# A change to a kernel

A Trainium2 kernel in raw Bass. Each change is traced through the code before it is run; then its result is given, and at the end why.

## The inputs

From the reference program:

~~~python
kernel_name = 'mk_pixart_resid_d1_seqx_r4_c5c29e'
~~~

The reference program's inputs, by name, type and shape:

~~~text
x: float32 [8, 256, 512]
ctx_2048: float32 [8, 256, 512]
itok_B_779_1933: int32 [8]
L0_ffn_gate_w: float32 [512, 8]
L0_ffn_w1: float32 [8, 512, 2048]
L0_ffn_b1: float32 [8, 2048]
L0_ffn_w2: float32 [8, 2048, 512]
L0_ffn_b2: float32 [8, 512]
L0_ffn_wd: float32 [8, 512, 32]
L0_ffn_wu: float32 [8, 32, 512]
L0_ffn_sw1: float32 [512, 2048]
L0_ffn_sb1: float32 [2048]
L0_ffn_sw2: float32 [2048, 512]
L0_ffn_sb2: float32 [512]
L0_ffn_swd: float32 [512, 32]
L0_ffn_swu: float32 [32, 512]
~~~

## The kernel

This version passes the check below. Parts that the changes do not touch are left out, as marked.

~~~python
from contextlib import ExitStack
import concourse.bass as bass
from concourse import mybir
import numpy as np
F32 = mybir.dt.float32
BF16 = mybir.dt.bfloat16
I32 = mybir.dt.int32
ALU = mybir.AluOpType
ACT = mybir.ActivationFunctionType
X_AXIS = mybir.AxisListType.X
P = 128
B, C, L = 8, 256, 512
T, D = B * C, L
HEADS, HD = 8, 32
GROUPS = T // P
GH = P // HD
QT = L // P
UNITS = GH * QT
SCALE = 1.0 / (64 ** 0.5 * float(np.log(20)))
EPS = 1e-5
E, TOPK, RANK = 8, 2, 32
F = 4 * D
CAP = int(T * 1.25 / E)
SLOTS = TOPK * CAP
CH = SLOTS // P
KB, FB = D // P, F // P
PASS = 256
GPP = PASS // P
PASSES = GROUPS // GPP
DROPPED = 1 << 14
WIDE = RANK * 3
NX, NS = 4, 4
NPH = 8
NST = 3
WINDOWS = GROUPS // 2
EARLY = 8
EARLY_GROUPS = GROUPS - 2
HP = P // TOPK
def over(stream):
    return next(stream, "over") == "over"
def work_order():
    plan = []
    def add(*unit):
        plan.append(unit)
    def prepare(g):
        for name, gaps in (("stats", 1), ("aggr", 1), ("rstd", 4), ("norm", 1), ("x_hi", 1), ("x_lo", 1), ("c_lo", 1), ("bounce", 1)):
            add(name, g)
            for _ in range(gaps):
                yield
    def value_step(n):
        g, t = divmod(n, QT)
        for k in range(2):
            add("values", g, t, k)
            yield
    def finish(g):
        for q in range(QT):
            add("den", g, q)
            yield
        add("attn", g)
        yield
        add("resid", g)
        yield
        for name, gaps in (("stats2", 1), ("aggr2", 1), ("rstd2", 4), ("norm2", 1), ("x2_hi", 1), ("x2_lo", 1)):
            add(name, g)
            for _ in range(gaps):
                yield
    def tokens(g):
        add("turn", g)
        for _ in range(3):
            yield
        add("gate", g)
        yield
        add("xt_lo", g)
        yield
        add("logit", g)
    def max_rows(g):
        add("rows", g)
        for h in range(GH):
            yield
            add("row", g, h)
    def shared_weights():
        add("w_load", 0)
        add("w_load", 1)
        yield
        for k in range(8):
            add("w_split", k)
            if k + 2 < 8:
                add("w_load", k + 2)
            yield
        add("wd", E)
        add("wu", E)
        yield
    def shared_up(p):
        add("rank", p)
        yield
        for fb in range(FB):
            add("up", p, fb)
            yield
    def shared_down(p):
        for c in range(GPP):
            for fb in range(FB):
                add("down", p, c, fb)
                yield
            yield
            add("y", p, c)
    def route(part):
        for k in range(33 if part == 0 else 21):
            add("route", part, k)
            yield
        for _ in range(12 if part == 0 else 2):
            yield
        add("place", part)
        for k in range(10):
            add("slot", part, k)
            yield
    def scatter(first, last):
        for g in range(first, last):
            for k in range(TOPK):
                add("scatter", g, k)
                yield
    def one_of(streams):
        while streams and over(streams[0]):
            streams.pop(0)
    def scores_and_up(w):
        values = [value_step((2 * w - 1) * QT + QT - 1)] if w else []
        side = [finish(2 * w - 1)] if w else []
        for k, g in enumerate((2 * w, 2 * w + 1)):
            turned = [tokens(g - 2)] if w else []
            if g < GROUPS:
                add("turn_v", g)
            for i in range(EARLY if w and k == 0 and g < GROUPS else 0, UNITS):
                if g < GROUPS:
                    add("score", g, i)
                if values:
                    one_of(values)
                    one_of(values)
                else:
                    one_of(side)
                if w < 2 and i % 8 == 3:
                    next(weights, None)
                if i >= 12 or (k and not side):
                    one_of(turned)
                if k == 0 and i == 15 and g + 2 < GROUPS:
                    add("load", g + 2)
                if k == 1 and g < GROUPS:
                    if i == 0:
                        add("parts", g - 1)
                    if i == 4:
                        for _ in max_rows(g - 1):
                            pass
                if k and i == 11:
                    while side:
                        one_of(side)
                    if g + 2 < GROUPS:
                        add("load", g + 2)
                if i % 2:
                    yield
            while turned:
                one_of(turned)
        if g < GROUPS:
            add("parts", g)
    def exponentials_and_down(w):
        for k, g in enumerate((2 * w, 2 * w + 1)):
            if k == 1:
                side = [finish(g - 1)]
                if w == WINDOWS - 1:
                    side.append(early)
            elif w < WINDOWS - 1:
                side = [prepare(n) for n in (g + 2, g + 3)]
            else:
                add("start_routing")
                side = []
            values = []
            rows = max_rows(g + 1)
            for i in range(UNITS):
                add("exp", g, i)
                if k == 0 and i >= 4:
                    next(rows, None)
                if i >= 4 * k:
                    for _ in range(3 if k and i < 6 else 2):
                        one_of(side)
                if g == GROUPS - 2:
                    next(early)
                    next(early)
                if k == 1 and i >= UNITS - EARLY and g + 1 < GROUPS:
                    add("score", g + 1, i - (UNITS - EARLY))
                yield
                if i % GH == 1 and (i > GH or k == 1):
                    values = [value_step(g * QT + i // GH - 1)]
                if i % GH in (1, 3):
                    one_of(values)
            while side:
                one_of(side)
    def together(main, other, ratio):
        owed = 0.0
        for _ in main:
            owed += ratio
            while owed >= 1:
                owed -= 1
                next(other, None)
        for _ in other:
            pass
    def beside(*streams):
        streams = list(streams)
        while streams:
            streams = [s for s in streams if not over(s)]
            yield
    add("load", 0)
    add("load", 1)
    weights = shared_weights()
    add("small")
    for g in range(2):
        for _ in prepare(g):
            pass
        if g == 0:
            next(weights)
    add("fills")
    early = route(0)
    for w in range(WINDOWS):
        p = w - 2
        if p == 0:
            for _ in weights:
                pass
        together(scores_and_up(w), shared_up(p) if p >= 0 else iter(()), 22 / 12)
        together(exponentials_and_down(w), shared_down(p) if p >= 0 else iter(()), 1)
    together(scores_and_up(WINDOWS), beside(shared_up(6), scatter(0, EARLY_GROUPS)), 1)
    together(shared_down(6), route(1), 2)
    for _ in scatter(EARLY_GROUPS, GROUPS):
        pass
    def turn_slots(e):
        for c in range(CH):
            add("turn_x", e, c)
            for _ in range(6 if e else 4):
                yield
    def first_weights():
        add("wd", 0)
        for q in range(4):
            for _ in range(6):
                yield
            add("e_split", q)
    add("experts")
    add("gather", 0)
    for _ in shared_up(7):
        pass
    turning = turn_slots(0)
    for i, _ in enumerate(beside(shared_down(7), first_weights())):
        if i >= 8:
            next(turning, None)
    for _ in turning:
# ... lines 250 to 255 left out
        for fb in range(FB):
# ... lines 257 to 271 left out
        for _ in turning:
# ... lines 273 to 276 left out
def build(nc, x, ctx_in, itok, gate_w, w1, b1, w2, b2, wd, wu, sw1, sb1, sw2, sb2, swd, swu, out):
    stack = ExitStack()
    with stack:
        def sb(name, shape, dt):
            return stack.enter_context(nc.sbuf_tensor(name, shape, dt))
        def sem(name):
            return stack.enter_context(nc.semaphore(name))
        mm, tr = nc.tensor.matmul, nc.tensor.transpose
        dv, ac, gp = nc.vector, nc.scalar, nc.gpsimd
        x_rows = x.rearrange("b c l -> (b c) l")
        ctx_rows = ctx_in.rearrange("b c l -> (b c) l")
        parts_dram = nc.dram_tensor("split_parts", [2, 4, P, L], BF16, kind="Internal").ap()
        xn_rows = nc.dram_tensor("normed_rows", [T + P, 2 * D], BF16, kind="Internal").ap()
        table = nc.dram_tensor("slot_table", [E * SLOTS, 2], I32, kind="Internal").ap()
# ... lines 291 to 303 left out
        before = sb("before", [P, P], BF16)
# ... lines 305 to 307 left out
        b1rows, b1cols = sb("b1rows", [P, P], F32), sb("b1cols", [P, E * FB], F32)
        sb1rows, sb1cols = sb("sb1rows", [FB, P], F32), sb("sb1cols", [P, FB], F32)
# ... lines 310 to 318 left out
        def at(name, shape, dt, size):
            n = size
            for s in shape[1:]:
                n *= s
            t = nc.alloc_sbuf_tensor_at(name, shape, dt, offset=offset[0])
            offset[0] += n + (-n) % 64
            if offset[0] > limit:
                raise ValueError(f"{name} ends at {offset[0]}, {limit} is the limit")
            return t
# ... lines 328 to 334 left out
        QS = [at(f"QS{i}", [P, GH, L], BF16, 2) for i in range(NS)]
        KS = [at(f"KS{i}", [P, GH, L], BF16, 2) for i in range(NS)]
        VT = [at(f"VT{i}", [P, L], F32, 4) for i in range(2)]
        shh, shl = (hidden[:, k * FB * PASS:(k + 1) * FB * PASS].rearrange("p (f n) -> p f n", n=PASS) for k in range(2))
        hstage = [hidden[:, k * FB * PASS:(k + 1) * FB * PASS].bitcast(F32) for k in range(2)]
        prob = [hidden[:, 2 * FB * PASS + 2 * i * L:][:, 0:2 * L].bitcast(F32) for i in range(NPH)]
        split = [hidden[:, 2 * FB * PASS + (2 * NPH + 4 * i) * L:][:, 0:4 * L].rearrange("p (n l) -> p n l", l=L) for i in range(2)]
        rowmax = [at(f"rowmax{i}", [P, UNITS], F32, 4) for i in range(2)]
        MS = at("MS", [P, UNITS, HD], BF16, 2)
# ... lines 344 to 351 left out
        scales = at("scales", [P, B], F32, 4)
# ... lines 353 to 357 left out
        earlier = at("earlier", [P, GROUPS, TOPK * E], BF16, 2)
# ... lines 359 to 378 left out
        PB = stack.enter_context(nc.psum_tensor("banks", [P, 8, 512], F32))
        def bank(i):
            return PB[:, i, :]
# ... lines 382 to 384 left out
        s_fills = sem("s_fills")
        s_scale = sem("s_scale")
        s_b2 = sem("s_b2")
        s_bias, s_biasc = sem("s_bias"), sem("s_biasc")
# ... lines 389 to 391 left out
        s_eps, s_rstd, s_eps2, s_rstd2 = (sem(n) for n in ("s_eps", "s_rstd", "s_eps2", "s_rstd2"))
        s_xlo, s_clo, s_khi = sem("s_xlo"), sem("s_clo"), sem("s_khi")
        s_parts = sem("s_parts")
        s_stack = [sem(f"s_stack{i}") for i in range(NS)]
        s_vt, s_vtc = sem("s_vt"), sem("s_vtc")
        s_score, s_max, s_ms, s_rows, s_row = (sem(n) for n in ("s_score", "s_max", "s_ms", "s_rows", "s_row"))
        s_st, s_exp = sem("s_st"), sem("s_exp")
        s_pv, s_den, s_attn, s_out = (sem(n) for n in ("s_pv", "s_den", "s_attn", "s_out"))
# ... lines 400 to 402 left out
        s_x2t, s_x2tc, s_gate, s_logit, s_xt = (sem(n) for n in ("s_x2t", "s_x2tc", "s_gate", "s_logit", "s_xt"))
# ... lines 404 to 409 left out
        s_whi, s_wlo, s_wlog = sem("s_whi"), sem("s_wlo"), sem("s_wlog")
# ... lines 411 to 415 left out
        s_scatter, s_table, s_gather = sem("s_scatter"), sem("s_table"), sem("s_gather")
        s_et, s_etc = sem("s_et"), sem("s_etc")
        s_ytc, s_yt = sem("s_ytc"), sem("s_yt")
        CONSTANTS, FILLS = 9, NS + 3
# ... lines 420 to 424 left out
        score_bank, score_before, in_bank = {}, {}, {}
        for unit in plan:
            if unit[0] in ("score", "exp"):
# ... lines 428 to 433 left out
                else:
                    b = (0, 6, 1, 7)[i % 4] if w < 2 else i % 2
# ... lines 436 to 443 left out
        def up_no(p, fb):
            return p * FB + fb + 1
        def e_up_no(e, fb):
            return PASSES * FB + e * FB + fb + 1
        def down_no(p, c):
            return p * GPP + c + 1
        def e_down_no(e, d):
            return GROUPS + e * KB + d + 1
        def e_y_no(e, c):
            return GROUPS + e * CH + c + 1
        def yst_before(n, r):
            return 16 * ((n - r + 2) // 3)
        def low_no(e):
            return PASSES + e + 1
        def split_no(j):
            return 8 + j + 1
        def sync_program(sp):
            dma = nc.sync.dma_start
            for unit in plan:
# ... lines 463 to 482 left out
                elif kind == "bounce":
                    g = unit[1]
                    s = g % NS
                    if g >= NS:
                        sp.wait_ge(s_st, UNITS * (g - NS + 1))
                    sp.wait_ge(s_xlo, g + 1)
                    sp.wait_ge(s_clo, g + 1)
                    sp.wait_ge(s_khi, g + 1)
                    if g >= 2:
                        sp.wait_ge(s_stack[(g - 2) % NS], 96 * ((g - 2) // NS + 1))
                    dma(parts_dram[g % 2].rearrange("a p c -> p a c"), split[g % 2][:, :, :]).then_inc(s_parts, 16)
                    sp.wait_ge(s_parts, 16 * (g + 1))
                    for dst, parts in ((QS[s], (0, 1, 0)), (KS[s], (2, 2, 3))):
                        for k, which in enumerate(parts):
                            dma(dst[HD * k:HD * k + HD, :, :],
                                parts_dram[g % 2, which].rearrange("(h p) c -> p h c", p=HD)).then_inc(s_stack[s], 16)
                elif kind == "w_load":
                    n = unit[1]
                    if n >= 2:
                        sp.wait_ge(s_whi, n - 1)
                        sp.wait_ge(s_wlog, n - 1)
                    w, q = (sw1, n) if n < 4 else (sw2, n - 4)
                    src = (w.rearrange("(k p) f -> p k f", p=P)[:, :, q * 512:q * 512 + 512] if n < 4
                           else w.rearrange("(k p) d -> p k d", p=P)[:, q * 4:q * 4 + 4, :])
                    dma(hstage[n % 2].rearrange("p (a w) -> p a w", w=512), src).then_inc(s_hstage[n % 2], 16)
                elif kind == "wd":
                    e = unit[1]
# ... lines 510 to 569 left out
        def pool_program(pool):
# ... lines 571 to 586 left out
            for unit in plan:
# ... lines 588 to 592 left out
                elif kind == "rstd2":
                    g = unit[1]
                    pool.wait_ge(s_eps2, g + 1)
                    gp.tensor_tensor(mv[:, 1, 3:4], mv[:, 1, 2:3], half[:, :], ALU.pow).then_inc(s_rstd2, 1)
                elif kind == "fills":
                    pool.wait_ge(s_rstd, 2)
                    for i in range(NS):
                        gp.memset(KS[i][96:P, :, :], 1.0).then_inc(s_fills, 1)
                        pool.wait_ge(s_fills, i + 1)
                    gp.memset(wus[96:P, :], 0.0).then_inc(s_fills, 1)
                    pool.wait_ge(s_fills, NS + 1)
                    for i in range(2):
                        gp.memset(low[i][96:P, :], 1.0).then_inc(s_fills, 1)
                        pool.wait_ge(s_fills, NS + 2 + i)
                elif kind == "w_split":
# ... lines 608 to 610 left out
                    cols = (slice(None), slice(q * 512, q * 512 + 512)) if n < 4 else (slice(q * 4, q * 4 + 4), slice(None))
                    pool.wait_ge(s_whi, n + 1)
                    gp.tensor_tensor(dst_lo[:, cols[0], cols[1]], hstage[n % 2].rearrange("p (a w) -> p a w", w=512),
                                     dst_hi[:, cols[0], cols[1]], ALU.subtract).then_inc(s_wlog, 1)
                elif kind == "y":
                    _, p, c = unit
                    g = p * GPP + c
                    pool.wait_ge(s_y, g + 1)
                    pool.wait_ge(s_x1st[g % NX], 16 * (g // NX + 1))
                    gp.dma_start(out[P * g:P * g + P, :], yout[g % 3][:, :], accum_op=ALU.add).then_inc(s_yst[g % 3], 16)
# ... lines 621 to 666 left out
        def act_program(act):
            act.wait_ge(s_pool, CONSTANTS)
            for unit in plan:
                kind = unit[0]
                if kind == "x_hi":
                    g = unit[1]
                    if g >= 2:
                        act.wait_ge(s_stack[(g - 2) % NS], 96 * ((g - 2) // NS + 1))
                    act.wait_ge(s_c[g % 2], 16 * (g // 2 + 1))
                    ac.activation(split[g % 2][:, 2, :], cin[g % 2][:, :], ACT.Copy).then_inc(s_khi, 1)
                elif kind == "fills":
                    act.wait_ge(s_scale, 1)
                    ac.activation(scales[:, :], scale_f[:, :], ACT.Ln).then_inc(s_act, 1)
                    act.wait_ge(s_scale, 2)
                elif kind == "turn_v":
                    g = unit[1]
                    act.wait_ge(s_vt, g + 1)
                    if g >= 2:
                        act.wait_ge(s_pv, QT * (g - 1))
                    if g == 0:
                        act.wait_ge(s_biasc, 2)
# ... lines 688 to 694 left out
                elif kind == "exp":
# ... lines 696 to 698 left out
                    if n >= NPH:
                        act.wait_ge(s_pv, (n - NPH) // GH + 1)
                    ac.activation(prob[n % NPH], bank(score_bank[unit]), ACT.Exp,
                                  scale=scales[:, g // 2:g // 2 + 1]).then_inc(s_exp, 1)
                elif kind == "turn":
                    g = unit[1]
# ... lines 705 to 722 left out
                elif kind == "up":
# ... lines 724 to 726 left out
                    if p == 0 and fb == 0:
                        act.wait_ge(s_wlog, 8)
# ... lines 729 to 746 left out
                elif kind == "route" and unit[2] == 2:
                    part = unit[1]
                    gs = slice(0, EARLY_GROUPS) if part == 0 else slice(EARLY_GROUPS, GROUPS)
                    act.wait_ge(s_rsub, part + 1)
                    ac.activation(probs[:, gs, :], probs[:, gs, :], ACT.Exp).then_inc(s_rexp, 1)
                elif kind == "experts":
                    act.wait_ge(s_pv, GROUPS * QT)
                    act.wait_ge(s_logit, GROUPS)
                    act.wait_ge(s_xt, GROUPS)
                    act.wait_ge(s_scatter, 16 * GROUPS * TOPK)
# ... lines 757 to 808 left out
        def half_of(ap, j=None):
            if j is None:
                return ap[:, 0:CAP].rearrange("p (c r) -> p c r", r=HP)
            return ap.rearrange("p (c r) -> p c r", r=P)[:, :, j * HP:j * HP + HP]
        def by_half(ap):
            return ap.rearrange("p (c j r) -> p j c r", j=TOPK, r=HP)
        E_TURN = [(4, 5)] + [(6, 7)] * (E - 1)
        def pair_no(kind, e, k):
            return e * (1 + FB + KB) + {"e_rank": 0, "e_up": 1, "e_down": 1 + FB}[kind] + k
        def pair(kind, e, k):
            return pair_no(kind, e, k) % 2 * 2
        def dve_program(dve):
            dve.wait_ge(s_pool, CONSTANTS)
            chain = 0
            def link(issued):
                nonlocal chain
                issued.then_inc(s_dve, 1)
                chain += 1
            for unit in plan:
# ... lines 828 to 849 left out
                elif kind == "x_hi":
                    g = unit[1]
                    if g >= 2:
                        dve.wait_ge(s_stack[(g - 2) % NS], 96 * ((g - 2) // NS + 1))
                    dve.wait_ge(s_dve, chain)
                    link(dv.tensor_copy(split[g % 2][:, 0, :], xn[:, :]))
                elif kind == "x_lo":
# ... lines 857 to 859 left out
                elif kind == "c_lo":
                    g = unit[1]
                    dve.wait_ge(s_khi, g + 1)
                    dve.wait_ge(s_c[g % 2], 16 * (g // 2 + 1))
                    dv.tensor_tensor(split[g % 2][:, 3, :], cin[g % 2][:, :], split[g % 2][:, 2, :], ALU.subtract).then_inc(s_clo, 1)
                elif kind == "fills":
                    dve.wait_ge(s_small, 96)
                    dv.tensor_copy(scale_f[:, :], scale_i[:, :]).then_inc(s_scale, 1)
                    dve.wait_ge(s_act, 1)
                    dv.tensor_scalar(scales[:, :], scales[:, :], SCALE, None, ALU.mult).then_inc(s_scale, 1)
                    link(dv.tensor_copy(b2parts[:, 0, :], b2f[:, :]))
                    dve.wait_ge(s_dve, chain)
                    link(dv.tensor_tensor(b2f[:, :], b2f[:, :], b2parts[:, 0, :], ALU.subtract))
                    dve.wait_ge(s_dve, chain)
                    link(dv.tensor_copy(b2parts[:, 1, :], b2f[:, :]))
                    dve.wait_ge(s_dve, chain)
                    dv.tensor_tensor(b2parts[:, 2, :], b2f[:, :], b2parts[:, 1, :], ALU.subtract).then_inc(s_b2, 1)
                    dve.wait_ge(s_bias, 1)
                    dv.tensor_copy(b1cols[:, :], bank(5)[:, 0:P]).then_inc(s_biasc, 1)
                    dv.tensor_copy(sb1cols[:, :], bank(5)[:, P:P + FB]).then_inc(s_biasc, 1)
                    dve.wait_ge(s_fills, FILLS)
                elif kind == "score":
                    _, g, i = unit
                    dve.wait_ge(s_score, nth[unit])
                    dv.reduce_max(rowmax[g % 2][:, i:i + 1], bank(score_bank[unit]), X_AXIS).then_inc(s_max, 1)
                elif kind == "parts":
                    g = unit[1]
# ... lines 887 to 977 left out
                elif kind == "up":
# ... lines 979 to 981 left out
                    if p < PASSES - 1:
                        if n == 0:
                            dve.wait_ge(s_wlog, 8)
# ... lines 985 to 1001 left out
                elif kind == "e_split":
# ... lines 1003 to 1005 left out
                    lo, hi = ((w1l[:, :, q * 512:q * 512 + 512], w1h[:, :, q * 512:q * 512 + 512]) if q < 4
                              else (w2l[:, (q - 4) * 4:(q - 4) * 4 + 4, :], w2h[:, (q - 4) * 4:(q - 4) * 4 + 4, :]))
                    dv.tensor_tensor(lo, stage[j % NST][:, :].rearrange("p (a w) -> p a w", w=512), hi, ALU.subtract).then_inc(s_wlo, 1)
                elif kind == "experts":
                    dve.wait_ge(s_pv, GROUPS * QT)
                    dve.wait_ge(s_scatter, 16 * GROUPS * TOPK)
# ... lines 1012 to 1016 left out
                    def wide(ap):
                        return ap[:, gs].unsqueeze(2).to_broadcast([P, n, E])
                    def over_groups(ap):
                        return ap.unsqueeze(1).to_broadcast([P, n, E])
# ... lines 1021 to 1104 left out
        def pe_program(pe):
            pe.wait_ge(s_pool, CONSTANTS)
            count_regs = [nc.tensor.alloc_register(f"count{k}") for k in range(TOPK * E)]
            def slot_cols(e, j):
                return nc.tensor.shape_register(4 * (e % 2) + j)
            def bank_cols(e, j):
                return nc.tensor.shape_register(4 * (e % 2) + 2 + j)
            def shared_bank(unit):
                n = shared_turn[unit]
                if n < 2:
                    pe.wait_ge(s_exp, 4 * UNITS)
                    pe.wait_ge(s_max, 4 * UNITS)
                else:
                    was = shared_unit[n - 2]
                    if was[0] == "rank":
                        pe.wait_ge(s_rgelu, was[1] + 1)
                    elif was[0] == "up":
                        pe.wait_ge(s_gelu, up_no(was[1], was[2]))
                    else:
                        pe.wait_ge(s_y, down_no(was[1], was[2]))
                return 6 + n % 2
            def wait_for_pair(kind, e, k):
                n = pair_no(kind, e, k) - 2
                if n < 0:
                    return
                e, k = divmod(n, 1 + FB + KB)
                if k == 0:
                    pe.wait_ge(s_rgelu, PASSES + e + 1)
                elif k <= FB:
                    pe.wait_ge(s_gelu, e_up_no(e, k - 1))
                else:
                    pe.wait_ge(s_ytc, e * KB + k - FB)
            for unit in plan:
# ... lines 1138 to 1152 left out
                elif kind == "score":
# ... lines 1154 to 1156 left out
                    if i == 0:
                        pe.wait_ge(s_stack[s], 96 * (g // NS + 1))
                    if g == 0 and i == 0:
                        pe.wait_ge(s_biasc, 2)
                    if score_bank[unit] in (4, 5) and i == 0:
                        pe.wait_ge(s_den, QT * (g - 1))
                    if score_bank[unit] in (4, 5) and i == 1:
                        pe.wait_ge(s_attn, g - 1)
# ... lines 1165 to 1187 left out
                elif kind == "exp":
# ... lines 1189 to 1191 left out
                    if g == 0 and i == 0:
                        pe.wait_ge(s_fills, FILLS)
                    if i == 0:
                        pe.wait_ge(s_row, GH * (g + 1))
                    was = score_before[unit]
                    if was[0] == "score":
# ... lines 1198 to 1201 left out
                elif kind == "values":
# ... lines 1203 to 1205 left out
                    if k == 0:
                        pe.wait_ge(s_exp, n0 + GH)
                        if t == 0:
                            pe.wait_ge(s_vtc, g + 1)
                            pe.wait_ge(s_row, GH * (g + 1))
                            if g >= 2:
                                pe.wait_ge(s_logit, g - 1)
                    for h in range(GH):
                        cols = slice(HD * h, HD * h + HD)
# ... lines 1215 to 1249 left out
                elif kind == "up":
                    _, p, fb = unit
                    if p == 0 and fb == 0:
                        pe.wait_ge(s_whi, 8)
                        pe.wait_ge(s_wlog, 8)
# ... lines 1255 to 1394 left out
        def _(engine):
            sync_program(engine)
        @block.gpsimd
        def _(engine):
            pool_program(engine)
        @block.scalar
        def _(engine):
            act_program(engine)
        @block.vector
        def _(engine):
            dve_program(engine)
        @block.tensor
        def _(engine):
            pe_program(engine)
_INPUTS = ["x", "ctx_2048", "itok_B_779_1933", "L0_ffn_gate_w", "L0_ffn_w1", "L0_ffn_b1", "L0_ffn_w2", "L0_ffn_b2",
           "L0_ffn_wd", "L0_ffn_wu", "L0_ffn_sw1", "L0_ffn_sb1", "L0_ffn_sw2", "L0_ffn_sb2", "L0_ffn_swd", "L0_ffn_swu"]
def kernel(**inputs):
# ... lines 1412 to 1415 left out
    for name in _INPUTS:
        a = np.ascontiguousarray(inputs[name])
        arrays[f"in_{name}"] = a
        args.append(nc.dram_tensor(f"in_{name}", a.shape, mybir.dt.from_np(a.dtype), kind="ExternalInput").ap())
    out = nc.dram_tensor("out_rows", (T + P, D), F32, kind="ExternalOutput").ap()
# ... lines 1421 to 1424 left out
~~~

## The check

Each version is built for the chip and then run in the instruction-level simulator with its race detector on. The run must end, and the outputs must be finite and agree with the reference within bounds. A version can fail by a data race, a semaphore race, a deadlock, NaN or inf, wrong values, a read of memory that it has not written, or a refusal by the build. The simulator fills memory that was never written with NaN and refuses most reads of bytes that still belong to an earlier tile.

## Change 1, to the kernel above

~~~diff
--- before.py
+++ after.py
@@ -28,6 +28,7 @@
 GPP = PASS // P
 PASSES = GROUPS // GPP
 DROPPED = 1 << 14
+STACK = 6 * GH
 WIDE = RANK * 3
 NX, NS = 4, 4
 NPH = 8
@@ -52,7 +53,7 @@
         for k in range(2):
             add("values", g, t, k)
             yield
-    def finish(g):
+    def average(g):
         for q in range(QT):
             add("den", g, q)
             yield
@@ -60,10 +61,15 @@
         yield
         add("resid", g)
         yield
-        for name, gaps in (("stats2", 1), ("aggr2", 1), ("rstd2", 4), ("norm2", 1), ("x2_hi", 1), ("x2_lo", 1)):
+    def norm2(g):
+        for name, gaps in (("stats2", 1), ("aggr2", 1), ("rstd2", 4), ("norm2", 1)):
             add(name, g)
             for _ in range(gaps):
                 yield
+    def rows2(g):
+        for name in ("x2_hi", "x2_lo"):
+            add(name, g)
+            yield
     def tokens(g):
         add("turn", g)
         for _ in range(3):
@@ -78,15 +84,18 @@
         for h in range(GH):
             yield
             add("row", g, h)
+    def scores(first, last):
+        for n in range(first, last):
+            add("score", n // UNITS, n % UNITS)
+            yield
     def shared_weights():
-        add("w_load", 0)
-        add("w_load", 1)
-        yield
         for k in range(8):
             add("w_split", k)
             if k + 2 < 8:
                 add("w_load", k + 2)
             yield
+        add("late_fills")
+        add("b2_parts")
         add("wd", E)
         add("wu", E)
         yield
@@ -96,18 +105,16 @@
         for fb in range(FB):
             add("up", p, fb)
             yield
-    def shared_down(p):
-        for c in range(GPP):
-            for fb in range(FB):
-                add("down", p, c, fb)
-                yield
+    def shared_down(p, c):
+        for fb in range(FB):
+            add("down", p, c, fb)
             yield
-            add("y", p, c)
+        add("y", p, c)
     def route(part):
         for k in range(33 if part == 0 else 21):
             add("route", part, k)
             yield
-        for _ in range(12 if part == 0 else 2):
+        for _ in range(8 if part == 0 else 2):
             yield
         add("place", part)
         for k in range(10):
@@ -118,55 +125,74 @@
             for k in range(TOPK):
                 add("scatter", g, k)
                 yield
-    def one_of(streams):
-        while streams and over(streams[0]):
-            streams.pop(0)
+    def one_of(streams, n=1):
+        for _ in range(n):
+            while streams and over(streams[0]):
+                streams.pop(0)
+    def open_window(w):
+        b = 2 * w - 1
+        downs = [shared_down(w - 2, 1)] if w >= 2 else []
+        score = scores(2 * w * UNITS + EARLY, (2 * w + 1) * UNITS) if w < WINDOWS else iter(())
+        placed = [scatter(0, EARLY_GROUPS)] if w == WINDOWS else []
+        for _ in value_step(b * QT + QT - 1):
+            next(score, None)
+        if w < WINDOWS:
+            add("turn_v", 2 * w)
+        earlier = [tokens(b - 1)]
+        chain = [average(b), norm2(b)]
+        n = 0
+        while chain:
+            n += 1
+            one_of(chain, 2)
+            one_of(downs, 2 if n < 8 else 1)
+            if n > 1:
+                one_of(earlier)
+            if n < 5:
+                next(score, None)
+            one_of(placed)
+        if w < WINDOWS:
+            add("turn_v", 2 * w + 1)
+            add("load", 2 * w + 2) if 2 * w + 2 < GROUPS else None
+        one_of(earlier, 9)
+        last, rows = [tokens(b)], [rows2(b)]
+        while last:
+            one_of(last)
+            one_of(rows)
+            one_of(downs, 2)
+        one_of(rows, 3)
+        one_of(downs, 99)
+        for _ in score:
+            pass
+        if w < WINDOWS:
+            add("parts", 2 * w)
+            if 2 * w + 3 < GROUPS:
+                add("load", 2 * w + 3)
+        return placed
     def scores_and_up(w):
-        values = [value_step((2 * w - 1) * QT + QT - 1)] if w else []
-        side = [finish(2 * w - 1)] if w else []
+        a = 2 * w
+        score = scores((a + 1) * UNITS, (a + 2) * UNITS)
+        rows = max_rows(a)
+        for n, _ in enumerate(shared_up(w - 1)):
+            if n >= 3:
+                next(rows, None)
+            next(score, None)
+        for _ in score:
+            pass
+        add("parts", a + 1)
+    def exponentials_and_down(w):
+        downs = [shared_down(w - 1, 0)] if w else []
         for k, g in enumerate((2 * w, 2 * w + 1)):
-            turned = [tokens(g - 2)] if w else []
-            if g < GROUPS:
-                add("turn_v", g)
-            for i in range(EARLY if w and k == 0 and g < GROUPS else 0, UNITS):
-                if g < GROUPS:
-                    add("score", g, i)
-                if values:
-                    one_of(values)
-                    one_of(values)
-                else:
-                    one_of(side)
-                if w < 2 and i % 8 == 3:
-                    next(weights, None)
-                if i >= 12 or (k and not side):
-                    one_of(turned)
-                if k == 0 and i == 15 and g + 2 < GROUPS:
-                    add("load", g + 2)
-                if k == 1 and g < GROUPS:
-                    if i == 0:
-                        add("parts", g - 1)
-                    if i == 4:
-                        for _ in max_rows(g - 1):
-                            pass
-                if k and i == 11:
-                    while side:
-                        one_of(side)
-                    if g + 2 < GROUPS:
-                        add("load", g + 2)
-                if i % 2:
-                    yield
-            while turned:
-                one_of(turned)
-        if g < GROUPS:
-            add("parts", g)
-    def exponentials_and_down(w):
-        for k, g in enumerate((2 * w, 2 * w + 1)):
+            score = iter(())
             if k == 1:
-                side = [finish(g - 1)]
+                side = [average(g - 1), norm2(g - 1), rows2(g - 1)]
                 if w == WINDOWS - 1:
                     side.append(early)
+                elif w == 0:
+                    side.append(weights)
             elif w < WINDOWS - 1:
                 side = [prepare(n) for n in (g + 2, g + 3)]
+                if w == 0:
+                    score = scores(UNITS, 2 * UNITS)
             else:
                 add("start_routing")
                 side = []
@@ -174,32 +200,31 @@
             rows = max_rows(g + 1)
             for i in range(UNITS):
                 add("exp", g, i)
-                if k == 0 and i >= 4:
+                next(score, None)
+                if k == 0 and w and i >= 4:
                     next(rows, None)
+                if w == 0 and k == 0 and i % 4 == 3:
+                    next(weights, None)
                 if i >= 4 * k:
-                    for _ in range(3 if k and i < 6 else 2):
-                        one_of(side)
+                    one_of(side, 3 if k and i < 6 else 2)
                 if g == GROUPS - 2:
                     next(early)
                     next(early)
                 if k == 1 and i >= UNITS - EARLY and g + 1 < GROUPS:
                     add("score", g + 1, i - (UNITS - EARLY))
-                yield
+                if i % 2:
+                    one_of(downs)
                 if i % GH == 1 and (i > GH or k == 1):
                     values = [value_step(g * QT + i // GH - 1)]
                 if i % GH in (1, 3):
                     one_of(values)
+            if k == 0 and w == 0:
+                add("parts", 1)
+                for _ in rows:
+                    pass
             while side:
                 one_of(side)
-    def together(main, other, ratio):
-        owed = 0.0
-        for _ in main:
-            owed += ratio
-            while owed >= 1:
-                owed -= 1
-                next(other, None)
-        for _ in other:
-            pass
+        one_of(downs, 99)
     def beside(*streams):
         streams = list(streams)
         while streams:
@@ -207,24 +232,41 @@
             yield
     add("load", 0)
     add("load", 1)
+    add("small")
+    add("w_load", 0)
     weights = shared_weights()
-    add("small")
-    for g in range(2):
-        for _ in prepare(g):
-            pass
-        if g == 0:
-            next(weights)
+    for _ in prepare(0):
+        pass
+    add("w_load", 1)
+    for _ in prepare(1):
+        pass
     add("fills")
+    for i, _ in enumerate(scores(0, UNITS)):
+        if i in (0, 4):
+            add("turn_v", i // 4)
+        if i in (6, 12):
+            add("load", 1 + i // 6)
+        if i % 4 == 3:
+            next(weights, None)
+    add("scales")
+    add("parts", 0)
+    for _ in max_rows(0):
+        pass
     early = route(0)
-    for w in range(WINDOWS):
-        p = w - 2
-        if p == 0:
-            for _ in weights:
-                pass
-        together(scores_and_up(w), shared_up(p) if p >= 0 else iter(()), 22 / 12)
-        together(exponentials_and_down(w), shared_down(p) if p >= 0 else iter(()), 1)
-    together(scores_and_up(WINDOWS), beside(shared_up(6), scatter(0, EARLY_GROUPS)), 1)
-    together(shared_down(6), route(1), 2)
+    exponentials_and_down(0)
+    for _ in weights:
+        pass
+    for w in range(1, WINDOWS):
+        open_window(w)
+        scores_and_up(w)
+        exponentials_and_down(w)
+    placed = open_window(WINDOWS)
+    routing = [route(1)]
+    for _ in shared_up(7):
+        one_of(routing, 2)
+        one_of(placed, 1)
+    one_of(routing, 99)
+    one_of(placed, 99)
     for _ in scatter(EARLY_GROUPS, GROUPS):
         pass
     def turn_slots(e):
@@ -238,13 +280,14 @@
             for _ in range(6):
                 yield
             add("e_split", q)
+    def last_down():
+        for c in range(GPP):
+            yield from shared_down(7, c)
     add("experts")
     add("gather", 0)
-    for _ in shared_up(7):
-        pass
     turning = turn_slots(0)
-    for i, _ in enumerate(beside(shared_down(7), first_weights())):
-        if i >= 8:
+    for i, _ in enumerate(beside(last_down(), first_weights())):
+        if i >= 13:
             next(turning, None)
     for _ in turning:
         pass
@@ -285,7 +328,6 @@
         dv, ac, gp = nc.vector, nc.scalar, nc.gpsimd
         x_rows = x.rearrange("b c l -> (b c) l")
         ctx_rows = ctx_in.rearrange("b c l -> (b c) l")
-        parts_dram = nc.dram_tensor("split_parts", [2, 4, P, L], BF16, kind="Internal").ap()
         xn_rows = nc.dram_tensor("normed_rows", [T + P, 2 * D], BF16, kind="Internal").ap()
         table = nc.dram_tensor("slot_table", [E * SLOTS, 2], I32, kind="Internal").ap()
         w1h, w1l = sb("w1h", [P, KB, F], BF16), sb("w1l", [P, KB, F], BF16)
@@ -391,7 +433,6 @@
         s_c = [sem(f"s_cin{i}") for i in range(2)]
         s_eps, s_rstd, s_eps2, s_rstd2 = (sem(n) for n in ("s_eps", "s_rstd", "s_eps2", "s_rstd2"))
         s_xlo, s_clo, s_khi = sem("s_xlo"), sem("s_clo"), sem("s_khi")
-        s_parts = sem("s_parts")
         s_stack = [sem(f"s_stack{i}") for i in range(NS)]
         s_vt, s_vtc = sem("s_vt"), sem("s_vtc")
         s_score, s_max, s_ms, s_rows, s_row = (sem(n) for n in ("s_score", "s_max", "s_ms", "s_rows", "s_row"))
@@ -422,7 +463,7 @@
         for unit in plan:
             kinds[unit[0]] = kinds.get(unit[0], 0) + 1
             nth[unit] = kinds[unit[0]]
-        score_bank, score_before, in_bank = {}, {}, {}
+        score_bank, score_before, in_bank, taken = {}, {}, {}, [0, 0]
         for unit in plan:
             if unit[0] in ("score", "exp"):
                 _, g, i = unit
@@ -432,7 +473,9 @@
                     if i >= 2:
                         score_before[unit] = ("score", g, i - 2)
                 else:
-                    b = (0, 6, 1, 7)[i % 4] if w < 2 else i % 2
+                    ring = (0, 6, 1, 7) if w == 0 else (0, 1)
+                    b = ring[taken[w == 0] % len(ring)]
+                    taken[w == 0] += 1
                     score_bank[unit] = b
                     score_before[unit] = in_bank.get(b)
                     in_bank[b] = unit
@@ -488,19 +531,16 @@
                     sp.wait_ge(s_xlo, g + 1)
                     sp.wait_ge(s_clo, g + 1)
                     sp.wait_ge(s_khi, g + 1)
-                    if g >= 2:
-                        sp.wait_ge(s_stack[(g - 2) % NS], 96 * ((g - 2) // NS + 1))
-                    dma(parts_dram[g % 2].rearrange("a p c -> p a c"), split[g % 2][:, :, :]).then_inc(s_parts, 16)
-                    sp.wait_ge(s_parts, 16 * (g + 1))
-                    for dst, parts in ((QS[s], (0, 1, 0)), (KS[s], (2, 2, 3))):
-                        for k, which in enumerate(parts):
-                            dma(dst[HD * k:HD * k + HD, :, :],
-                                parts_dram[g % 2, which].rearrange("(h p) c -> p h c", p=HD)).then_inc(s_stack[s], 16)
+                    for h in range(GH):
+                        for dst, parts in ((QS[s], (0, 1, 0)), (KS[s], (2, 2, 3))):
+                            for k, which in enumerate(parts):
+                                dma(dst[HD * k:HD * k + HD, h, :],
+                                    split[g % 2][HD * h:HD * h + HD, which, :]).then_inc(s_stack[s], 16)
                 elif kind == "w_load":
                     n = unit[1]
                     if n >= 2:
                         sp.wait_ge(s_whi, n - 1)
-                        sp.wait_ge(s_wlog, n - 1)
+                        sp.wait_ge(s_wlog, 4 * (n - 1))
                     w, q = (sw1, n) if n < 4 else (sw2, n - 4)
                     src = (w.rearrange("(k p) f -> p k f", p=P)[:, :, q * 512:q * 512 + 512] if n < 4
                            else w.rearrange("(k p) d -> p k d", p=P)[:, q * 4:q * 4 + 4, :])
@@ -595,8 +635,14 @@
                     pool.wait_ge(s_eps2, g + 1)
                     gp.tensor_tensor(mv[:, 1, 3:4], mv[:, 1, 2:3], half[:, :], ALU.pow).then_inc(s_rstd2, 1)
                 elif kind == "fills":
-                    pool.wait_ge(s_rstd, 2)
-                    for i in range(NS):
+                    pool.wait_ge(s_clo, 2)
+                    for i in range(2):
+                        gp.memset(KS[i][96:P, :, :], 1.0).then_inc(s_fills, 1)
+                        pool.wait_ge(s_fills, i + 1)
+                elif kind == "late_fills":
+                    pool.wait_ge(s_wlog, 32)
+                    pool.wait_ge(s_rstd2, 1)
+                    for i in range(2, NS):
                         gp.memset(KS[i][96:P, :, :], 1.0).then_inc(s_fills, 1)
                         pool.wait_ge(s_fills, i + 1)
                     gp.memset(wus[96:P, :], 0.0).then_inc(s_fills, 1)
@@ -610,8 +656,10 @@
                     dst_hi, dst_lo = (w1h, w1l) if n < 4 else (w2h, w2l)
                     cols = (slice(None), slice(q * 512, q * 512 + 512)) if n < 4 else (slice(q * 4, q * 4 + 4), slice(None))
                     pool.wait_ge(s_whi, n + 1)
-                    gp.tensor_tensor(dst_lo[:, cols[0], cols[1]], hstage[n % 2].rearrange("p (a w) -> p a w", w=512),
-                                     dst_hi[:, cols[0], cols[1]], ALU.subtract).then_inc(s_wlog, 1)
+                    whole, hi, lo = (hstage[n % 2].rearrange("p (a w) -> p a w", w=512), dst_hi[:, cols[0], cols[1]],
+                                     dst_lo[:, cols[0], cols[1]])
+                    for a in range(4):
+                        gp.tensor_tensor(lo[:, a], whole[:, a], hi[:, a], ALU.subtract).then_inc(s_wlog, 1)
                 elif kind == "y":
                     _, p, c = unit
                     g = p * GPP + c
@@ -671,20 +719,17 @@
                 if kind == "x_hi":
                     g = unit[1]
                     if g >= 2:
-                        act.wait_ge(s_stack[(g - 2) % NS], 96 * ((g - 2) // NS + 1))
+                        act.wait_ge(s_stack[(g - 2) % NS], 16 * STACK * ((g - 2) // NS + 1))
                     act.wait_ge(s_c[g % 2], 16 * (g // 2 + 1))
                     ac.activation(split[g % 2][:, 2, :], cin[g % 2][:, :], ACT.Copy).then_inc(s_khi, 1)
                 elif kind == "fills":
                     act.wait_ge(s_scale, 1)
                     ac.activation(scales[:, :], scale_f[:, :], ACT.Ln).then_inc(s_act, 1)
-                    act.wait_ge(s_scale, 2)
                 elif kind == "turn_v":
                     g = unit[1]
                     act.wait_ge(s_vt, g + 1)
                     if g >= 2:
                         act.wait_ge(s_pv, QT * (g - 1))
-                    if g == 0:
-                        act.wait_ge(s_biasc, 2)
                     ac.activation(VT[g % 2][:, :], bank(4), ACT.Copy).then_inc(s_vtc, 1)
                 elif kind == "row":
                     _, g, h = unit
@@ -696,6 +741,8 @@
                     _, g, i = unit
                     n = g * UNITS + i
                     act.wait_ge(s_st, n + 1)
+                    if n == 0:
+                        act.wait_ge(s_scale, 2)
                     if n >= NPH:
                         act.wait_ge(s_pv, (n - NPH) // GH + 1)
                     ac.activation(prob[n % NPH], bank(score_bank[unit]), ACT.Exp,
@@ -725,7 +772,7 @@
                     n = p * FB + fb
                     act.wait_ge(s_up, n + 1)
                     if p == 0 and fb == 0:
-                        act.wait_ge(s_wlog, 8)
+                        act.wait_ge(s_wlog, 32)
                     if n >= 4:
                         act.wait_ge(s_hl, n - 3)
                     b = 6 + shared_turn["up", p, fb] % 2
@@ -749,11 +796,6 @@
                     gs = slice(0, EARLY_GROUPS) if part == 0 else slice(EARLY_GROUPS, GROUPS)
                     act.wait_ge(s_rsub, part + 1)
                     ac.activation(probs[:, gs, :], probs[:, gs, :], ACT.Exp).then_inc(s_rexp, 1)
-                elif kind == "experts":
-                    act.wait_ge(s_pv, GROUPS * QT)
-                    act.wait_ge(s_logit, GROUPS)
-                    act.wait_ge(s_xt, GROUPS)
-                    act.wait_ge(s_scatter, 16 * GROUPS * TOPK)
                 elif kind == "e_split":
                     j = unit[1]
                     e, q = divmod(j, 8)
@@ -850,7 +892,7 @@
                 elif kind == "x_hi":
                     g = unit[1]
                     if g >= 2:
-                        dve.wait_ge(s_stack[(g - 2) % NS], 96 * ((g - 2) // NS + 1))
+                        dve.wait_ge(s_stack[(g - 2) % NS], 16 * STACK * ((g - 2) // NS + 1))
                     dve.wait_ge(s_dve, chain)
                     link(dv.tensor_copy(split[g % 2][:, 0, :], xn[:, :]))
                 elif kind == "x_lo":
@@ -865,8 +907,13 @@
                 elif kind == "fills":
                     dve.wait_ge(s_small, 96)
                     dv.tensor_copy(scale_f[:, :], scale_i[:, :]).then_inc(s_scale, 1)
+                elif kind == "scales":
                     dve.wait_ge(s_act, 1)
                     dv.tensor_scalar(scales[:, :], scales[:, :], SCALE, None, ALU.mult).then_inc(s_scale, 1)
+                    dve.wait_ge(s_bias, 1)
+                    dv.tensor_copy(b1cols[:, :], bank(5)[:, 0:P]).then_inc(s_biasc, 1)
+                    dv.tensor_copy(sb1cols[:, :], bank(5)[:, P:P + FB]).then_inc(s_biasc, 1)
+                elif kind == "b2_parts":
                     link(dv.tensor_copy(b2parts[:, 0, :], b2f[:, :]))
                     dve.wait_ge(s_dve, chain)
                     link(dv.tensor_tensor(b2f[:, :], b2f[:, :], b2parts[:, 0, :], ALU.subtract))
@@ -874,10 +921,6 @@
                     link(dv.tensor_copy(b2parts[:, 1, :], b2f[:, :]))
                     dve.wait_ge(s_dve, chain)
                     dv.tensor_tensor(b2parts[:, 2, :], b2f[:, :], b2parts[:, 1, :], ALU.subtract).then_inc(s_b2, 1)
-                    dve.wait_ge(s_bias, 1)
-                    dv.tensor_copy(b1cols[:, :], bank(5)[:, 0:P]).then_inc(s_biasc, 1)
-                    dv.tensor_copy(sb1cols[:, :], bank(5)[:, P:P + FB]).then_inc(s_biasc, 1)
-                    dve.wait_ge(s_fills, FILLS)
                 elif kind == "score":
                     _, g, i = unit
                     dve.wait_ge(s_score, nth[unit])
@@ -981,7 +1024,7 @@
                     h_out = hf[n % 2][:, n % 4 // 2 * PASS:][:, 0:PASS]
                     if p < PASSES - 1:
                         if n == 0:
-                            dve.wait_ge(s_wlog, 8)
+                            dve.wait_ge(s_wlog, 32)
                         dve.wait_ge(s_hha, n + 1)
                     else:
                         dve.wait_ge(s_gelu, n + 1)
@@ -1006,9 +1049,6 @@
                     lo, hi = ((w1l[:, :, q * 512:q * 512 + 512], w1h[:, :, q * 512:q * 512 + 512]) if q < 4
                               else (w2l[:, (q - 4) * 4:(q - 4) * 4 + 4, :], w2h[:, (q - 4) * 4:(q - 4) * 4 + 4, :]))
                     dv.tensor_tensor(lo, stage[j % NST][:, :].rearrange("p (a w) -> p a w", w=512), hi, ALU.subtract).then_inc(s_wlo, 1)
-                elif kind == "experts":
-                    dve.wait_ge(s_pv, GROUPS * QT)
-                    dve.wait_ge(s_scatter, 16 * GROUPS * TOPK)
                 elif kind in ("route", "slot"):
                     part, k = unit[1], unit[2]
                     first, last = (0, EARLY_GROUPS) if part == 0 else (EARLY_GROUPS, GROUPS)
@@ -1112,8 +1152,8 @@
             def shared_bank(unit):
                 n = shared_turn[unit]
                 if n < 2:
-                    pe.wait_ge(s_exp, 4 * UNITS)
-                    pe.wait_ge(s_max, 4 * UNITS)
+                    pe.wait_ge(s_exp, 2 * UNITS)
+                    pe.wait_ge(s_max, 2 * UNITS)
                 else:
                     was = shared_unit[n - 2]
                     if was[0] == "rank":
@@ -1155,9 +1195,7 @@
                     h, t = divmod(i, QT)
                     s = g % NS
                     if i == 0:
-                        pe.wait_ge(s_stack[s], 96 * (g // NS + 1))
-                    if g == 0 and i == 0:
-                        pe.wait_ge(s_biasc, 2)
+                        pe.wait_ge(s_stack[s], 16 * STACK * (g // NS + 1))
                     if score_bank[unit] in (4, 5) and i == 0:
                         pe.wait_ge(s_den, QT * (g - 1))
                     if score_bank[unit] in (4, 5) and i == 1:
@@ -1189,8 +1227,8 @@
                     _, g, i = unit
                     t, h = divmod(i, GH)
                     s = g % NS
-                    if g == 0 and i == 0:
-                        pe.wait_ge(s_fills, FILLS)
+                    if i == 0 and g < NS:
+                        pe.wait_ge(s_fills, g + 1)
                     if i == 0:
                         pe.wait_ge(s_row, GH * (g + 1))
                     was = score_before[unit]
@@ -1208,6 +1246,8 @@
                         if t == 0:
                             pe.wait_ge(s_vtc, g + 1)
                             pe.wait_ge(s_row, GH * (g + 1))
+                            if g == 0:
+                                pe.wait_ge(s_biasc, 2)
                             if g >= 2:
                                 pe.wait_ge(s_logit, g - 1)
                     for h in range(GH):
@@ -1251,7 +1291,7 @@
                     _, p, fb = unit
                     if p == 0 and fb == 0:
                         pe.wait_ge(s_whi, 8)
-                        pe.wait_ge(s_wlog, 8)
+                        pe.wait_ge(s_wlog, 32)
                     b = shared_bank(unit)
                     f0 = fb * P
                     n = 0
~~~

### Trace

1. The diff, in order.
- `STACK = 6 * GH` = 24, the new number of stack DMAs per group.
- `finish` becomes `average`, `norm2`, `rows2`; `scores(first, last)` is new.
- `shared_weights` loses its two opening loads and gains `late_fills` and `b2_parts`. `shared_down` takes one `c`. The route gap goes from 12 to 8.
- `open_window`, `scores_and_up`, `exponentials_and_down` and the top-level order are rewritten; shared up runs one window earlier.
- `parts_dram` and `s_parts` go.
- Exp banks: ring (0,6,1,7) only for w == 0, then (0,1), indexed by `taken`.
- `bounce` becomes 24 SBUF-to-SBUF DMAs.
- `w_split` is four Pool instructions, so `s_wlog` counts to 32.
- Fills are split in two. The waits on `FILLS`, `s_biasc`, `s_scale` and at `experts` move or go.

2. Is every unit emitted once, and in a usable order? `scores(0,16)` covers group 0. In window 0 with k = 0, sixteen `next(score)` calls cover group 1. With k = 1 and i from 8 to 15, `score(2, 0..7)` is added; `open_window(1)` starts at 2*16+8 = 40 and ends at 48, which is `score(2, 8..15)`. `scores_and_up(1)` gives 48..63, group 3. The last early scores are `score(14, 0..7)` at w = 6. At w = 7, k = 1, `g + 1 < GROUPS` is false. No duplicates and no gaps.

3. Values. For k = 0, i = 5, 9, 13 give t = 0, 1, 2. For k = 1, i = 1 gives the previous group's t = 3, then 0, 1, 2. `open_window` supplies `b*QT + QT - 1`, the odd group's t = 3. All 64 steps appear.

4. Parts and rows. `parts 0` and `max_rows(0)` stand before window 0. `parts 1` and the whole of `rows` come after k = 0. In window w, `parts 2w` closes `open_window`. `rows(2w)` is spread over the 17 yields of `shared_up` from n = 3, which is 14 calls for the 5 needed. `parts 2w+1` follows, and its rows take the 12 calls from i = 4. The single `MS` is refilled only after the previous rows in plan order.

5. Can `hidden` be overwritten too early by the earlier up? `up(p)` is in `scores_and_up(p+1)`, `down(p,0)` in `exponentials_and_down(p+1)`, and `down(p,1)` in `open_window(p+2)`, since w - 2 = p. `one_of(downs, 99)` drains it before `up(p+1)`. At w = 8 it is `down(6,1)`, then `shared_up(7)`. `hstage` shares those bytes, and the first up waits `s_wlog` 32 and `s_whi` 8. That closes the reuse.

6. `bounce`. Old: `(h p) c -> p h c` put row 32h+p at partition p, head h. New: `dst[HD*k:HD*k+HD, h, :]` from `split[g%2][HD*h:HD*h+HD, which, :]`, both [32,512], the same mapping with the partition in dim 0. The increment is 24*16 = 384, as in `16 * STACK * (g // NS + 1)`. Group 4 raises slot 0 to 768. `x_hi` on ACT and DVE waits for group g-2's full count before rewriting `split`, and `bounce` waits `s_xlo`, `s_clo` and `s_khi`. The dropped DRAM wait protected a buffer that no longer exists.

7. Does a partial count of one group mix with the next on the same slot? Group g+4's DMAs wait for `s_st` of group g, whose scores waited for the full earlier count. The Trainium skill's DMA page warns of two DMAs in flight sharing a semaphore. Here the waits take only the total of the batch, so nothing is misread.

8. `w_split`: `lo`, `whole` and `hi` are [P,4,512] in both branches (KB = 4, or four rows of w2), so `[:, a]` is [P,512] in SBUF, legal for Pool. Four increments for each of eight splits give 32. `w_load` n waits 4*(n-1), meaning splits 0..n-2, which include the last user of `hstage[n%2]`. For n = 2 that is 4, the whole of split 0. The three later waits read 32.

9. Fills. `fills` raises `s_fills` to 2, `late_fills` to 3, 4, then 5 (`wus`) and 6, 7 (`low`). PE exp for g < 4 waits g+1, so each `KS[g]` is covered. Who orders `wus` and `low` before PE reads them in `down(0, 0)`? The weights stream runs four splits during scores 0, four in k = 0, and `late_fills` in k = 1 behind `rows2(0)`. Pool waits `s_fills` to 7, then issues `rstd2` for group 1 in `open_window(1)`. Pass 0 needs the normed, turned tokens of group 1, which need that value. The order therefore exists transitively, although no direct `FILLS` wait remains on PE or DVE. The wait `s_rstd2 >= 1` in `late_fills` is met by Pool's earlier unit, so there is no cycle.

10. Scales. DVE raises `s_scale` to 1, ACT takes `Ln` and raises `s_act`, DVE multiplies in `scales`, and ACT at n == 0 waits `s_scale` 2. Ordered. `b2_parts` chains its in-place updates and `s_small` was awaited earlier on DVE.

11. Bias in bank 5. DVE reads it in `scales`, after all group 0 scores. PE's wait moved to `values` of g = 0. `turn_v` evacuates bank 4, and now falls among group 0's scores, as it already followed the early scores of even groups; group 0's scores therefore should lie outside bank 4. Group 1 scores may use 4 and 5. `score(1,1)` is issued before `values(0)`: is bank 5 still being read? PE exp(0,0) waits `s_row` 4; the rows come from `parts 0`, which DVE executes after the two bias copies, and DVE is strict FIFO. That orders it.

12. A newer exposure: `score(1, i)` from i = 6 on follows `values(0, 0)`. If PV of group 0 shared banks 4 or 5 with group 1's scores, sums would be destroyed. The bank lines of `values` are left out. `values` waits `s_logit, g - 1`, which reaches only group g-2, and the score wait `s_den, QT * (g - 1)` also reaches g-2. Both fit banks by parity. This remains unproved.

13. Exp ring: 32 exps in window 0 use 0,6,1,7 and `score_before` follows `in_bank`. Shared units take 6 and 7 after `s_exp` 32, and all 32 are issued before `rank 0`. Window 1 uses 0 and 1 only.

14. Loads: `load 2` at i = 6 follows `turn_v 0`, `load 3` at i = 12 follows `turn_v 1`; later, `load 2w+2` and `2w+3` follow both `turn_v` units and `average(b)`. No circular plan order appears.

15. Removed `experts` waits on ACT and DVE. Their following `e_split` work reads stages brought in by sync DMAs. The diff removes those engines' `experts` branches whole, so this rests on unchanged lines. `up(7)` now stands before `experts`, so w1's readers are earlier in the plan than `e_split`.

16. Routing: `next(early)` runs 32 times out of 51 yields, so no StopIteration. Tokens 12 and 13 are done in `open_window(7)`, and 14 and 15 before `route(1)`.

17. Forecast: the counts and reuse distances that are printed agree. The riskiest new access is the group 1 scores beside group 0's values; the g-2 waits suggest separate banks but do not prove it. Next is the `low`/`wus` fill, closed by Pool's `rstd2` order. A pass is the likelier result.

Verdict before the run: it passes the check (chance of passing: 66 in 100).

### Result

The version passed the check. It also gave the right result on a Trainium2 chip.

## Why change 1 passed

A near version failed with a data race:

~~~text
RaceCondition: Serialization hazard (Pool instruction with Q7 core 6 writing SBUF partitions 96-111 then Pool instruction with Q7 core 0 writing SBUF partitions 96-111): the earlier instruction is Pool instruction #53 and engine Pool is only synchronized with Pool instructions through #52 when the current instruction issues; two Q7 cores both reading, or both writing, the same 16 SBUF partitions at the same time can corrupt data and hang the Pool engine (seen on trn2 hardware). Make the Pool engine wait for the earlier instruction's completion before it issues the current one.
Earlier instruction:
[cut]
~~~

From that version to this one:

~~~diff
--- before.py
+++ after.py
@@ -642,4 +642,5 @@
                 elif kind == "late_fills":
                     pool.wait_ge(s_wlog, 32)
+                    pool.wait_ge(s_rstd2, 1)
                     for i in range(2, NS):
                         gp.memset(KS[i][96:P, :, :], 1.0).then_inc(s_fills, 1)
~~~

The change moves two `KS` memsets, the `wus` memset and the `low` memsets into `late_fills`. In window 0 with `k == 1`, `side` is `average(0)`, `norm2(0)`, `rows2(0)`, then `weights`. Pool's `rstd2` for group 0 therefore falls after the eighth `w_split` and just before `late_fills`.

`pool.wait_ge(s_wlog, 32)` covers the splits but not that `rstd2`. It writes `mv[:, 1, 3:4]` on all partitions, so its core 6 writes partitions 96-111. The next memset writes `KS[i][96:P, :, :]`; its cores count from partition 96, so core 0 writes 96-111.

The message names exactly this: core 6, then core 0, with Pool synchronized only through #52. The message prints no opcode, but the added `pool.wait_ge(s_rstd2, 1)` waits for the completion of that `rstd2`, it is the only differing line, and with it the race is gone. Instruction #53 is therefore that `rstd2`.

The rule comes from the message: two Q7 cores must not write the same 16 partitions at once, even at different bytes. The Trainium skill's GPSIMD page adds that consecutive Pool instructions are no barrier between cores. Later memsets are separated by their own `s_fills` waits. Before the change all fills stood behind `pool.wait_ge(s_rstd, 2)`; the early ones now wait `s_clo` 2.

The trace in hindsight. Step 9 came nearest but missed the real risk. It treats the deciding wait only as "met by Pool's earlier unit, so there is no cycle" and never asks which Q7 cores share partitions 96-111.

Step 8: "The three later waits read 32" is true of the first `up` on ACT, DVE and PE. It leaves out a fourth wait at 32, the new one in `late_fills` on Pool.

Steps 11 and 12 guessed at bank choices ("should lie outside bank 4"), and step 15 rested on unchanged lines. The pass and the correct chip result remove the doubt about observed results there, without showing those lines.

To carry over. When Pool work is moved behind another Pool instruction and its operand starts at a nonzero partition, map both instructions' Q7 cores from their own start partitions and check for a completion wait on the immediately preceding instruction, even when the bytes differ.
